# A change to a kernel

A Trainium2 kernel in raw Bass. Each change is traced through the code before it is run; then its result is given, and at the end why.

## The inputs

From the reference program:

~~~python
kernel_name = 'mk_prb_d1_jaxref_r8_2837e1'
~~~

The reference program's inputs, by name, type and shape:

~~~text
L0_attn_hidden_states: float32 [8, 512, 128]
L0_attn_Wq: float32 [128, 128]
L0_attn_bq: float32 [128]
L0_attn_Wk: float32 [128, 128]
L0_attn_bk: float32 [128]
L0_attn_Wv: float32 [128, 128]
L0_attn_bv: float32 [128]
L0_attn_Wo: float32 [128, 128]
L0_attn_bo: float32 [128]
L0_attn_Wpk: float32 [128, 128]
L0_attn_bpk: float32 [128]
L0_attn_Wpq: float32 [128, 128]
L0_attn_bpq: float32 [128]
L0_attn_rel_emb: float32 [64, 128]
L0_attn_ln_g: float32 [128]
L0_attn_ln_b: float32 [128]
L0_ffn_router_w: float32 [8, 128]
L0_ffn_w1_w: float32 [8, 512, 128]
L0_ffn_w1_b: float32 [8, 512]
L0_ffn_w2_w: float32 [8, 128, 512]
L0_ffn_w2_b: float32 [8, 128]
L0_ffn_wg_w: float32 [8, 512, 128]
L0_ffn_wg_b: float32 [8, 512]
~~~

## The kernel

This version passes the check below. Parts that the changes do not touch are left out, as marked.

~~~python
from contextlib import ExitStack
import numpy as np
import concourse.bass as bass
# ... lines 4 to 9 stand in the diff
P = 128
B, S, H = 8, 512, 128
NH, HD = 16, 8
NT = S // P
SPAN = 32
NPOS = 2 * SPAN
E, F = 8, 512
NF = F // P
EPS = 1e-5
SCALE = 1.0 / float(np.sqrt(np.float32(HD * 3)))
SEQ_A = (0, 0, 1, 1, 0, 2)
SEQ_B = (0, 1, 0, 1, 2, 0)
KR = len(SEQ_A) * HD
REC_ROWS = KR + 3
REC_Q, REC_K63, REC_K0, REC_K = 0, 1, 2, 3
BLK = 64
BAND_HI = 57
BAND_LO = 64
NB = BAND_HI + BAND_LO + 1
TAIL = 2 * BLK - 1 - BAND_LO
WROW = NB + TAIL
PITCH = 264
WIN = 3 * BLK
QOFF = BAND_LO - BAND_HI
KSTART = QOFF + TAIL
BW = S + 2 * BLK
GH = 4
NG = B * NH // GH
LAG = 3
def bucket_rows():
    rel = np.arange(-(S - 1), S)
    mid = SPAN // 2
    a = np.where((rel < mid) & (rel > -mid), mid - 1, np.abs(rel)).astype(np.float32)
    lg = np.ceil(np.log(a / np.float32(mid)) / np.float32(np.log((2 * SPAN - 1) / mid))
                 * np.float32(mid - 1)) + mid
    b = np.where(a <= mid, rel, lg * np.sign(rel)).astype(np.int32)
    return np.clip(b + SPAN, 0, NPOS - 1)
def constants():
    rows = bucket_rows()
    at = lambda delta: rows[delta + S - 1]
    assert all(at(d) == NPOS - 1 for d in range(BAND_HI + 1, S)) and all(at(-d) == 0 for d in range(BAND_LO, S))
    pick_k = np.zeros((NPOS, NB + 2), np.float32)
    pick_q = np.zeros((NPOS, NB + 2), np.float32)
    for t in range(NB):
        pick_k[at(BAND_HI - t), t] += 1
        pick_q[at(t - BAND_LO), t] += 1
# ... lines 56 to 60 left out
    headmask = (np.arange(H)[:, None] // HD == np.arange(NH)[None, :]).astype(np.float32)
    before = np.broadcast_to(np.tril(np.ones((E, E), np.float32), -1).reshape(1, E * E), (P, E * E))
    return {"ident": np.eye(P, dtype=np.float32), "pick_k": pick_k, "pick_q": pick_q,
            "headmask": headmask, "before": np.ascontiguousarray(before)}
def chain(eng, sem, base, total):
    count = [0]
    def step(ins, wait=True):
        count[0] += 1
        assert count[0] <= total
        ins.then_inc(sem, 1)
        if wait:
            eng.wait_ge(sem, base + count[0])
    return step
def wait_apart(eng, passed, *waits):
    for sem, value in waits:
        eng.wait_ge(sem, value)
    eng.sem_inc(passed, 1)
def build(nc, a):
    with ExitStack() as top:
        dram = lambda name, shape, dt=F32: nc.dram_tensor(name, shape, dt, kind="Internal").ap()
        scratch = {
            "rec": dram("rec", [B * NH, REC_ROWS, 4 * S], BF16),
            "tab": dram("tab", [NH, KR, 2 * NB], BF16),
            "xnt": dram("xnt", [B, P, S]),
            "gate": dram("gate", [E, B * S]),
            "val": dram("val", [B, P, NH * NT * HD]),
            "skew": dram("skew", [GH, 2, NT * P * PITCH]),
            "ctx": dram("ctx", [B, S, H]),
            "yt": dram("yt", [B, P, S]),
# ... lines 90 to 92 left out
        setup_and_project(nc, a, scratch, ident)
        experts(nc, a, scratch)
        attention(nc, scratch, ident)
        output(nc, a, scratch, ident)
def setup_and_project(nc, a, scratch, ident):
    rec, tab = scratch["rec"], scratch["tab"]
    with ExitStack() as ctx:
        sb = lambda name, shape, dt=F32: ctx.enter_context(nc.sbuf_tensor("a_" + name, shape, dt))
        psb = lambda name: ctx.enter_context(nc.psum_tensor("a_ps_" + name, [P, S], F32))
        sem = lambda name: ctx.enter_context(nc.semaphore("a_" + name))
        names = ["Wq", "Wk", "Wv", "Wpk", "Wpq"]
        w = {n: sb(n, [P, H]) for n in names}
        bc = {n: sb(n, [P, H]) for n in ("bv_bc", "bpk_bc", "bpq_bc", "g_bc", "b_bc")}
        col = {n: sb(n, [P, 1]) for n in ("bq", "bk")}
        router = sb("router", [P, E])
        before = sb("before", [P, E * E])
        headmask = sb("headmask", [P, NH])
        pick = {n: sb(n, [NPOS, NB + 2]) for n in ("pick_k", "pick_q")}
        rel = sb("rel", [NPOS, H])
# ... lines 112 to 117 left out
        re = sb("re", [NPOS, H])
        ret = sb("ret", [P, NPOS])
        pos = sb("pos", [NPOS, 2, H])
# ... lines 121 to 125 left out
        x = sb("x", [P, NT, H])
        xn = sb("xn", [P, NT, H])
        xnt = sb("xnt", [P, S])
# ... lines 129 to 135 left out
        lg, ex, pr, sel, gt = (sb(n, [P, NT, E]) for n in ("lg", "ex", "pr", "sel", "gt"))
        big = sb("big", [P, NT, E, E])
        eq = sb("eq", [P, NT, E, E])
        mx, sm = sb("mx", [P, NT]), sb("sm", [P, NT])
        gts = sb("gts", [NT * E, P])
        ps_x, ps_q, ps_k, ps_v, ps_l, ps_w, ps_g = (psb(n) for n in "xqkvlwg")
        loaded, inited, xloaded, stored, ones_ready = (sem(n) for n in
                                                       ("loaded", "inited", "xloaded", "stored", "ones_ready"))
        dch, rstd_in, rstd_out, xn_ready = sem("dch"), sem("rstd_in"), sem("rstd_out"), sem("xn_ready")
        xnt_ps, xnt_ready, qk_ps, vl_ps, k_ready, far_ps, far_out = (sem(n) for n in (
            "xnt_ps", "xnt_ready", "qk_ps", "vl_ps", "k_ready", "far_ps", "far_out"))
        X_ready, high, rest, middle, low = (sem(n) for n in ("X_ready", "high", "rest", "middle", "low"))
        fhigh, frest, fmiddle, flow = (sem(n) for n in ("fhigh", "frest", "fmiddle", "flow"))
        val_ready, lg_ready, ex_ready, gt_ready, gt_ps, gts_ready = (sem(n) for n in (
            "val_ready", "lg_ready", "ex_ready", "gt_ready", "gt_ps", "gts_ready"))
        re_ready, ret_ps, ret_ready, pos_ps, pos_ready, tab_ps, tab_ready = (sem(n) for n in (
            "re_ready", "ret_ps", "ret_ready", "pos_ps", "pos_ready", "tab_ps", "tab_ready"))
        srstd_in, srstd_out, tables = sem("srstd_in"), sem("srstd_out"), sem("tables")
        sch, passed = sem("sch"), sem("passed")
        loads = [(ident[:, :], a["ident"]), (router[:, :], a["router_t"]), (before[:, :], a["before"]),
                 (headmask[:, :], a["headmask"]), (rel[:, :], a["rel_emb"])]
        loads += [(w[n][:, :], a[n]) for n in names]
        loads += [(bc[n][:, :], a[n]) for n in bc]
        loads += [(col[n][:, :], a[n + "_col"]) for n in col]
        loads += [(pick[n][:, :], a[n]) for n in pick]
        NLOAD = 16 * len(loads)
# ... lines 162 to 166 left out
        def _(sp):
            for dst, src in loads:
                sp.dma_start(dst, src).then_inc(loaded, 16)
            sp.wait_ge(ones_ready, 2)
            for slot in range(GH):
                for term in range(2):
                    dst = scratch["skew"][slot, term].rearrange("(t p c) -> p t c", t=NT, p=P)
                    sp.dma_start(dst, zeros[:, :].rearrange("p (t c) -> p t c", t=NT)).then_inc(inited, 16)
# ... lines 175 to 182 left out
            with sp.Fori(0, B) as b:
                sp.dma_start(x[:, :, :], a["x"][bass.ds(b, 1)].rearrange("o (t p) c -> p (o t) c", p=P)
                             ).then_inc(xloaded, 16)
                rec_b = rec[bass.ds(b * NH, NH)]
                sp.wait_ge(xnt_ready, b + 1)
                sp.dma_start(scratch["xnt"][bass.ds(b, 1)].rearrange("o p s -> (o p) s"), xnt[:, :]).then_inc(stored, 16)
                sp.wait_ge(val_ready, b + 1)
                sp.dma_start(scratch["val"][bass.ds(b, 1)].rearrange("o p c -> (o p) c"),
                             val[:, :, :, :].rearrange("p h t d -> p (h t d)")).then_inc(stored, 16)
                sp.wait_ge(gts_ready, b + 1)
                sp.dma_start(scratch["gate"][:, bass.ds(b * S, S)].rearrange("e (t k) -> t e k", t=NT),
# ... lines 194 to 199 left out
                wait_apart(sp, passed, (low, b + 1))
                for g in range(6):
                    rows = slice(g * HD, (g + 1) * HD)
# ... lines 203 to 205 left out
                wait_apart(sp, passed, (stored, (b + 1) * (16 * STORES)))
            sp.wait_ge(inited, 16 * (n_init + n_tab))
        @block.gpsimd
        def _(pool):
# ... lines 210 to 215 left out
            with pool.Fori(0, B) as b:
# ... lines 217 to 219 left out
        def _(pe):
            pe.wait_ge(loaded, NLOAD)
# ... lines 222 to 224 left out
            nc.tensor.matmul(ps_q[0:NPOS, 0:H], ret[:, :], w["Wpk"][:, :], start=True, stop=True)
            nc.tensor.matmul(ps_k[0:NPOS, 0:H], ret[:, :], w["Wpq"][:, :], start=True, stop=True).then_inc(pos_ps, 1)
# ... lines 227 to 230 left out
            with pe.Fori(0, B) as b:
                pe.wait_ge(xn_ready, b + 1)
                for t in range(NT):
                    last = nc.tensor.transpose(ps_x[:, t * P:(t + 1) * P], xn[:, t, :], ident[:, :])
                last.then_inc(xnt_ps, 1)
                pe.wait_ge(xnt_ready, b + 1)
                for t in range(NT):
                    tok = xnt[:, t * P:(t + 1) * P]
                    nc.tensor.matmul(ps_l[:, t * E:(t + 1) * E], tok, router[:, :], start=True, stop=True)
                    last = nc.tensor.matmul(ps_v[:, t * H:(t + 1) * H], tok, w["Wv"][:, :], start=True, stop=True)
                last.then_inc(vl_ps, 1)
                nc.tensor.matmul(ps_k[:, :], w["Wk"][:, :], xnt[:, :], start=True, stop=True)
                nc.tensor.matmul(ps_q[:, :], w["Wq"][:, :], xnt[:, :], start=True, stop=True).then_inc(qk_ps, 1)
# ... lines 244 to 247 left out
                nc.tensor.transpose(ps_g[0:NT * E, 0:P], gt[:, :, :].rearrange("p t e -> p (t e)"),
                                    ident[:, :]).then_inc(gt_ps, 1)
        @block.scalar
        def _(act):
            act.wait_ge(ret_ps, 1)
            nc.scalar.activation(ret[:, :], ps_x[:, 0:NPOS], ACT.Copy).then_inc(ret_ready, 1)
            act.wait_ge(tables, 5)
            with act.Fori(0, B) as b:
                act.wait_ge(xnt_ps, b + 1)
                nc.scalar.activation(xnt[:, :], ps_x[:, :], ACT.Copy).then_inc(xnt_ready, 1)
# ... lines 258 to 260 left out
                nc.scalar.activation(X[:, REC_K, :], ps_k[:, :], ACT.Identity, bias=col["bk"][:, :]).then_inc(k_ready, 1)
                nc.scalar.activation(X[:, REC_Q, :], ps_q[:, :], ACT.Identity, bias=col["bq"][:, :])
                nc.scalar.activation(X[:, REC_K63, :], ps_k[:, :], ACT.Identity, bias=bk63[:, :])
                nc.scalar.activation(X[:, REC_K0, :], ps_k[:, :], ACT.Identity, bias=bk0[:, :]).then_inc(X_ready, 1)
                act.wait_ge(X_ready, b + 1)
                nc.scalar.activation(XP[:, 0], X[:, :, :], ACT.Copy).then_inc(high, 1)
                act.wait_ge(far_ps, b + 1)
                nc.scalar.activation(far[:, :], ps_w[0:2 * NH, :], ACT.Copy).then_inc(far_out, 1)
                act.wait_ge(far_out, b + 1)
                nc.scalar.activation(farp[:, 0, :], far[:, :], ACT.Copy).then_inc(fhigh, 1)
                act.wait_ge(rest, b + 1)
                nc.scalar.activation(XP[:, 1], XR[:, :, :], ACT.Copy).then_inc(middle, 1)
                act.wait_ge(frest, b + 1)
                nc.scalar.activation(farp[:, 1, :], farr[:, :], ACT.Copy).then_inc(fmiddle, 1)
                act.wait_ge(gt_ps, b + 1)
                nc.scalar.activation(gts[:, :], ps_g[0:NT * E, 0:P], ACT.Copy).then_inc(gts_ready, 1)
                act.wait_ge(stored, (b + 1) * (16 * STORES))
        @block.vector
        def _(dve):
            def rstd(step, rows, cols, sent, returned, back):
                v, y, t1, t2, out = (m[0:rows, 0:cols] for m in (vv, r0, r1, r2, rs))
                dve.wait_ge(returned, back)
                step(nc.vector.tensor_tensor(t1, y, y, ALU.mult))
                step(nc.vector.tensor_tensor(t2, t1, v, ALU.mult))
                step(nc.vector.tensor_scalar(t1, t2, -0.5, 1.5, ALU.mult, ALU.add))
                step(nc.vector.tensor_tensor(out, t1, y, ALU.mult))
            dve.wait_ge(loaded, NLOAD)
# ... lines 288 to 292 left out
            step(nc.vector.tensor_scalar(re[:, :], rel[:, :], mv[0:NPOS, 0, 0:1], rs[0:NPOS, 0:1], ALU.subtract, ALU.mult))
            step(nc.vector.tensor_tensor(re[:, :], re[:, :], bc["g_bc"][0:NPOS, :], ALU.mult))
            nc.vector.tensor_tensor(re[:, :], re[:, :], bc["b_bc"][0:NPOS, :], ALU.add).then_inc(re_ready, 1)
            dve.wait_ge(pos_ps, 1)
            nc.vector.tensor_tensor(pos[:, 0, :], ps_q[0:NPOS, 0:H], bc["bpk_bc"][0:NPOS, :], ALU.add)
            nc.vector.tensor_tensor(pos[:, 1, :], ps_k[0:NPOS, 0:H], bc["bpq_bc"][0:NPOS, :], ALU.add).then_inc(pos_ready, 1)
# ... lines 299 to 303 left out
            step(nc.vector.tensor_tensor(tabr[:, :, :], diffs, tabp[:, 0], ALU.subtract))
            step(nc.vector.tensor_copy(tabp[:, 1], tabr[:, :, :]))
            nc.vector.tensor_tensor(tabp[:, 2], tabr[:, :, :], tabp[:, 1], ALU.subtract).then_inc(tables, 1)
            nc.vector.tensor_tensor(bk63[:, :], col["bk"][:, :], tabf[:, 0, NB:NB + 1], ALU.add).then_inc(tables, 1)
            nc.vector.tensor_tensor(bk0[:, :], col["bk"][:, :], tabf[:, 0, NB + 1:NB + 2], ALU.add).then_inc(tables, 1)
            for f in range(2):
                nc.vector.tensor_scalar(wfar[:, f, :], headmask[:, :], tabf[:, 1, NB + f:NB + f + 1], None,
                                        ALU.mult).then_inc(tables, 1)
            dve.wait_ge(tables, 5)
            L = 20
            with dve.Fori(0, B) as b:
                step = chain(dve, dch, b * L, L)
                dve.wait_ge(xloaded, (b + 1) * 16)
                for t in range(NT):
                    step(nc.vector.bn_stats(st[:, t, :], x[:, t, :]), wait=False)
                wait_apart(dve, passed, (dch, b * L + NT))
                for t in range(NT):
                    step(nc.vector.bn_aggr(mv[:, t, :], st[:, t, :]), wait=t == NT - 1)
                nc.vector.tensor_scalar_add(vv[:, :], mv[:, :, 1], EPS).then_inc(rstd_in, 1)
                rstd(step, P, NT, rstd_in, rstd_out, b + 1)
                for t in range(NT):
                    ins = nc.vector.tensor_scalar(xn[:, t, :], x[:, t, :], mv[:, t, 0:1], rs[:, t:t + 1],
                                                  ALU.subtract, ALU.mult)
                ins.then_inc(xn_ready, 1)
                dve.wait_ge(vl_ps, b + 1)
                step(nc.vector.tensor_reduce(mx[:, :], ps_l[:, 0:NT * E].rearrange("p (t e) -> p t e", e=E), AX, ALU.max))
                nc.vector.tensor_tensor(lg[:, :, :], ps_l[:, 0:NT * E].rearrange("p (t e) -> p t e", e=E),
                                        mx[:, :].unsqueeze(2).to_broadcast([P, NT, E]), ALU.subtract).then_inc(lg_ready, 1)
                nc.vector.tensor_tensor(val[:, :, :, :].rearrange("p h t d -> p t h d"),
                                        ps_v[:, :].rearrange("p (t h d) -> p t h d", t=NT, h=NH),
                                        bc["bv_bc"][:, :].rearrange("p (h d) -> p h d", h=NH).unsqueeze(1).to_broadcast(
                                            [P, NT, NH, HD]), ALU.add).then_inc(val_ready, 1)
                dve.wait_ge(ex_ready, b + 1)
                step(nc.vector.tensor_reduce(sm[:, :], ex[:, :, :], AX, ALU.add))
                step(nc.vector.reciprocal(mx[:, :], sm[:, :]))
                step(nc.vector.tensor_tensor(pr[:, :, :], ex[:, :, :], mx[:, :].unsqueeze(2).to_broadcast([P, NT, E]), ALU.mult))
                other = pr[:, :, :].unsqueeze(2).to_broadcast([P, NT, E, E])
                own = pr[:, :, :].unsqueeze(3).to_broadcast([P, NT, E, E])
                nc.vector.tensor_tensor(big[:, :, :, :], other, own, ALU.is_gt)
                step(nc.vector.tensor_tensor(eq[:, :, :, :], other, own, ALU.is_equal))
                flat = lambda m: m[:, :, :, :].rearrange("p t e f -> p t (e f)")
                step(nc.vector.tensor_tensor(flat(eq), flat(eq), before[:, :].unsqueeze(1).to_broadcast([P, NT, E * E]), ALU.mult))
                step(nc.vector.tensor_tensor(big[:, :, :, :], big[:, :, :, :], eq[:, :, :, :], ALU.add))
                step(nc.vector.tensor_reduce(sel[:, :, :], big[:, :, :, :], AX, ALU.add))
                nc.vector.scalar_tensor_tensor(out=gt[:, :, :], in0=sel[:, :, :], scalar=2.0, in1=pr[:, :, :],
                                               op0=ALU.is_lt, op1=ALU.mult).then_inc(gt_ready, 1)
                dve.wait_ge(high, b + 1)
                nc.vector.tensor_tensor(XR[:, :, :], X[:, :, :], XP[:, 0], ALU.subtract).then_inc(rest, 1)
                dve.wait_ge(fhigh, b + 1)
                nc.vector.tensor_tensor(farr[:, :], far[:, :], farp[:, 0, :], ALU.subtract).then_inc(frest, 1)
                dve.wait_ge(middle, b + 1)
                nc.vector.tensor_tensor(XP[:, 2], XR[:, :, :], XP[:, 1], ALU.subtract).then_inc(low, 1)
                dve.wait_ge(fmiddle, b + 1)
                nc.vector.tensor_tensor(farp[:, 2, :], farr[:, :], farp[:, 1, :], ALU.subtract).then_inc(flow, 1)
                dve.wait_ge(stored, (b + 1) * (16 * STORES))
def experts(nc, a, scratch):
    with ExitStack() as ctx:
# ... lines 361 to 470 stand in the diff
        sb = lambda name, shape, dt=F32: ctx.enter_context(nc.sbuf_tensor("c_" + name, shape, dt))
        psb = lambda name: ctx.enter_context(nc.psum_tensor("c_ps_" + name, [P, S], F32))
        sem = lambda name: ctx.enter_context(nc.semaphore("c_" + name))
        recs = [sb(f"rec{i}", [REC_ROWS, GH, 4 * S], BF16) for i in range(2)]
        tabs = [sb(f"tab{i}", [KR, GH, 2 * NB], BF16) for i in range(2)]
        terms = [sb(f"terms{i}", [P, 2, NT, WROW]) for i in range(2)]
        wide = [sb(f"wide{j}", [P, 2, NT, BW]) for j in range(GH)]
        prob = sb("prob", [P, 4, S])
        probt = [sb(f"probt{i}", [P, GH, NT, S]) for i in range(2)]
        low = sb("low", [P, 16])
        rsum = sb("rsum", [P, GH, NT])
        rinv = [sb(f"rinv{i}", [P, GH, NT]) for i in range(2)]
        vin = sb("vin", [P, GH * NT, HD])
        vz = sb("vz", [P, GH * NT, 32])
        osb = sb("osb", [P, S])
        cout = sb("cout", [P, NT, GH * HD])
        ps_c, ps_o = psb("c"), psb("o")
        ps_s = [psb(f"s{i}") for i in range(4)]
        ps_t = [psb(f"t{i}") for i in range(2)]
        rec_in = [sem(f"rec_in{i}") for i in range(2)]
        rk_in = [sem(f"rk_in{i}") for i in range(2)]
        skew_out = [sem(f"skew_out{j}") for j in range(GH)]
        skew_in = [sem(f"skew_in{j}") for j in range(GH)]
        cleared, corners, v_in, v_ready, ctx_out = (sem(n) for n in ("cleared", "corners", "v_in", "v_ready", "ctx_out"))
        cq_ps, ck_ps, cq_sb, ck_sb, tails = sem("cq_ps"), sem("ck_ps"), sem("cq_sb"), sem("ck_sb"), sem("tails")
        s_ready, m_ready, p_ready, t_ready = sem("s_ready"), sem("m_ready"), sem("p_ready"), sem("t_ready")
        evac = {"dve": sem("evac_dve"), "act": sem("evac_act")}
        pv_done, o_sb, o_t, c_ready = sem("pv_done"), sem("o_sb"), sem("o_t"), sem("c_ready")
        r_ready, passed = sem("r_ready"), sem("passed")
        TILES = GH * NT
        on_dve = [t for t in range(TILES) if t % NT == 1]
        on_act = [t for t in range(TILES) if t not in on_dve]
        PV_AT = (2, 4, 6, 8)
        OUT_AT, FLIP_AT, NORM_AT = 9, 11, 12
        def evacuated(eng, g, t):
            who, mine = ("dve", on_dve) if t in on_dve else ("act", on_act)
            eng.wait_ge(evac[who], g * len(mine) + mine.index(t) + 1)
        def after(G):
            return G[0] + 1, 1 - G[1]
        def before(G):
            return G[0] - 1, 1 - G[1]
# ... lines 512 to 515 left out
        def groups(eng, run):
            run((0, 0), True, False)
            run((1, 1), False, False)
            with eng.Fori(1, NG // 2 - 1) as u:
# ... lines 520 to 523 left out
        def reused(eng, sem, value):
            if not isinstance(value, int) or value > 0:
                eng.wait_ge(sem, value)
        block = ctx.enter_context(nc.Block())
        @block.sync
        def _(sp):
            def load_rec(G):
                g, side = G
                mine = rec[bass.ds(g * GH, GH)].rearrange("h r c -> r h c")
                into = recs[side]
                hg = g % (NH // GH)
                sp.dma_start(tabs[side][:, :, :], tab[bass.ds(hg * GH, GH)].rearrange("h r c -> r h c")).then_inc(rec_in[side], 16)
                sp.dma_start(into[:, :, 0:S], mine[:, :, 0:S]).then_inc(rec_in[side], 16)
                sp.dma_start(into[0:KR, :, 3 * S:4 * S], mine[0:KR, :, 3 * S:4 * S]).then_inc(rec_in[side], 16)
                sp.dma_start(into[:, :, S:3 * S], mine[:, :, S:3 * S]).then_inc(rk_in[side], 16)
            def read_skew(G, j, fresh=False):
                g = G[0]
                if not fresh:
                    wait_apart(sp, passed, (s_ready, (g - 1) * TILES + (j + 1) * NT))
                    wait_apart(sp, passed, (m_ready, (g - 1) * TILES + (j + 1) * NT))
                wait_apart(sp, passed, (skew_out[j], (g + 1) * 32))
                for half in range(2):
                    for term in range(2):
                        flat = skew[j, term]
                        src = bass.AP(flat.tensor, flat.offset + half * BLK * PITCH + term * KSTART,
                                      [[PITCH, BLK], [P * PITCH, NT], [1, WIN]])
                        whole = wide[j][half * BLK:(half + 1) * BLK, term, :, :]
                        dst = bass.AP(whole.tensor, whole.offset + half * BLK,
                                      [list(whole.ap[0]), [BW + P, NT], [1, WIN]])
                        sp.dma_start(dst, src).then_inc(skew_in[j], 16)
            def load_v(G):
                g = G[0]
                b, hg = g // (NH // GH), g % (NH // GH)
                sp.dma_start(vin[:, :, :], scratch["val"][bass.ds(b, 1), :, bass.ds(hg * (GH * NT * HD), GH * NT * HD)]
                             .rearrange("o p (c d) -> (o p) c d", d=HD)).then_inc(v_in, 16)
            def store_ctx(g):
                b, hg = g // (NH // GH), g % (NH // GH)
                dst = scratch["ctx"][bass.ds(b, 1), :, bass.ds(hg * (GH * HD), GH * HD)]
                sp.wait_ge(c_ready, g + 1)
                sp.dma_start(dst.rearrange("o (t p) c -> p (o t) c", p=P), cout[:, :, :]).then_inc(ctx_out, 16)
# ... lines 564 to 569 left out
            def run(G, first, last):
                g = G[0]
                for j in range(GH):
                    if j == GH - 1 and not (isinstance(g, int) and g >= NG - 2):
                        wait_apart(sp, passed, (s_ready, (g + 1) * TILES))
                        load_rec(after(after(G)))
                    if not last or j + 3 < GH:
                        if first and j == 0:
                            sp.wait_ge(cleared, GH)
                        read_skew(*ahead(G, j, 3), fresh=first and j == 0)
                    if j == 1:
                        if not first:
                            wait_apart(sp, passed, (v_ready, g + 1))
                        load_v(G)
                    if j == 3 and not first:
# ... lines 585 to 589 left out
        def _(pool):
            for m in wide:
                for i in range(NT):
                    nc.gpsimd.memset(m[:, 1, i, i * P:i * P + BLK], 0.0)
                    ins = nc.gpsimd.memset(m[:, 1, i, i * P + WIN:i * P + WIN + BLK], 0.0)
                ins.then_inc(corners, 1)
            nc.gpsimd.memset(vz[:, :, :], 0.0).then_inc(v_ready, 1)
            pool.wait_ge(v_ready, 1)
            def tail(G, j):
                n = G[0] * GH + j
                m = terms[j % 2]
                wait_apart(pool, passed, (cq_sb, n + 1))
                nc.gpsimd.tensor_copy(m[:, 0, :, NB:WROW], m[:, 0, :, NB - 1:NB].to_broadcast([P, NT, TAIL])).then_inc(tails, 1)
                wait_apart(pool, passed, (ck_sb, n + 1))
                nc.gpsimd.tensor_copy(m[:, 1, :, 0:TAIL], m[:, 1, :, TAIL:TAIL + 1].to_broadcast([P, NT, TAIL])).then_inc(tails, 1)
            def write_skew(G, j, fresh=False):
                g = G[0]
                wait_apart(pool, passed, (tails, (g * GH + j + 1) * 2))
                if not fresh:
                    wait_apart(pool, passed, (skew_in[j], g * 64))
                for half in range(2):
                    flat = skew[j, 0]
                    dst = bass.AP(flat.tensor, flat.offset + half * BLK * PITCH + QOFF,
                                  [[PITCH + 1, BLK], [P * PITCH, 2 * NT], [1, WROW]])
                    rows = slice(half * BLK, (half + 1) * BLK)
                    pool.dma_start(dst, terms[j % 2][rows, :, :, :].rearrange("p a t c -> p (a t) c")).then_inc(skew_out[j], 16)
# ... lines 616 to 618 left out
            def run(G, first, last):
                g = G[0]
                for j in range(GH):
                    if j == 3:
                        wait_apart(pool, passed, (v_in, (g + 1) * 16), *([] if first else [(pv_done, g)]))
                        nc.gpsimd.tensor_copy(vz[:, :, 0:HD], vin[:, :, :]).then_inc(v_ready, 1)
                    if not last:
# ... lines 626 to 629 left out
        def _(pe):
            def content_terms(G, j, first_ever=False):
                g, side = G
                if not first_ever:
                    pe.wait_ge(ck_sb, g * GH + j)
                if j == 0:
                    pe.wait_ge(rec_in[side], (g - side) * 24 + 48)
                for i in range(NT):
                    last = nc.tensor.matmul(ps_c[:, i * NB:(i + 1) * NB], recs[side][0:KR, j, i * P:(i + 1) * P],
                                            tabs[side][:, j, 0:NB], start=True, stop=True)
                last.then_inc(cq_ps, 1)
            def key_terms(G, j):
                g, side = G
                pe.wait_ge(cq_sb, g * GH + j + 1)
                for i in range(NT):
                    last = nc.tensor.matmul(ps_c[:, i * NB:(i + 1) * NB], recs[side][0:KR, j, 3 * S + i * P:3 * S + (i + 1) * P],
                                            tabs[side][:, j, NB:2 * NB], start=True, stop=True)
                last.then_inc(ck_ps, 1)
            def scores(G, t, reuse):
                j, i = divmod(t, NT)
                g, side = G
                r, k = recs[side][:, j, :], wide[j]
# ... lines 652 to 654 left out
                if i == 0:
                    if j == 0:
                        pe.wait_ge(rk_in[side], (g - side) * 8 + 16)
# ... lines 658 to 662 left out
                at = BLK + i * P
                nc.tensor.matmul(out[:, 0:edge], q, r[:, S:S + edge], start=True, stop=False, skip_group_check=True)
                if i < NT - 1:
# ... lines 666 to 670 left out
                    nc.tensor.matmul(out[BLK:P, edge:far], k[:, 1, i + 1, at + BLK:at + P], ident[:, 0:BLK],
                                     start=False, stop=False, skip_group_check=True)
                if i > 0:
                    nc.tensor.matmul(out[0:BLK, i * P - BLK:i * P], k[:, 1, i - 1, at:at + BLK],
                                     ident[:, BLK:P], start=False, stop=False, skip_group_check=True)
                nc.tensor.matmul(out[:, i * P:edge], k[:, 1, i, at:at + P], ident[:, :], is_transpose=True,
                                 start=False, stop=True, skip_group_check=True).then_inc(s_ready, 1)
            def transposes(G, t, reuse):
# ... lines 679 to 682 left out
                for kt in range(NT):
                    last = nc.tensor.transpose(ps_t[t % 2][:, kt * P:(kt + 1) * P], prob[:, t % 4, kt * P:(kt + 1) * P], ident[:, :])
                last.then_inc(t_ready, 1)
            def weigh_values(G, kt):
                g, side = G
# ... lines 688 to 692 left out
                for j in range(GH):
                    out = nc.tensor.matmul(ps_o[32 * j:32 * j + 32, :], vz[:, j * NT + kt, :], probt[side][:, j, kt, :],
# ... lines 695 to 697 left out
            def flip_sums(g):
                pe.wait_ge(o_sb, g + 1)
                for i in range(NT):
                    ins = nc.tensor.transpose(ps_o[:, i * P:(i + 1) * P], osb[:, i * P:(i + 1) * P], ident[:, :])
                ins.then_inc(o_t, 1)
# ... lines 703 to 707 left out
            def run(G, first, last):
                for t in range(TILES):
                    j, i = divmod(t, NT)
                    if i == 1 and not last:
                        content_terms(after(G), j)
                    if i == 2 and not last:
                        key_terms(after(G), j)
                    if t + LAG < TILES:
                        scores(G, t + LAG, not (first and t + LAG < 4))
                    elif not last:
                        scores(after(G), t + LAG - TILES, True)
                    transposes(G, t, not (first and t < 2))
                    if not first:
# ... lines 721 to 729 left out
        def _(dve):
# ... lines 731 to 745 left out
            def lowest(G, t):
                j, i = divmod(t, NT)
# ... lines 748 to 751 left out
                wait_apart(dve, passed, *waits)
                s = ps_s[t % 4][:, :]
                nc.vector.tensor_tensor_reduce(out=s, in0=s, in1=wide[j][:, 0, i, BLK:BLK + S], scale=-SCALE, scalar=3.0e38,
                                               op0=ALU.add, op1=ALU.min, accum_out=low[:, t:t + 1]).then_inc(m_ready, 1)
            def take_transposes(G, t):
                g, side = G
                dve.wait_ge(t_ready, g * TILES + t + 1)
                j, i = divmod(t, NT)
                nc.vector.tensor_copy(probt[side][:, j, :, i * P:(i + 1) * P], ps_t[t % 2][:, :].rearrange("p (k q) -> p k q", k=NT)
                                      ).then_inc(evac["dve"], 1)
            def invert(G, j):
                g, side = G
                dve.wait_ge(p_ready, g * TILES + (j + 1) * NT)
                nc.vector.reciprocal(rinv[side][:, j, :], rsum[:, j, :]).then_inc(r_ready, 1)
            def normalise(G):
                g, side = G
# ... lines 768 to 770 left out
                nc.vector.tensor_tensor(cout[:, :, :].rearrange("p t (j d) -> p t j d", j=GH),
                                        ps_o[:, :].rearrange("p (t j d) -> p t j d", t=NT, j=GH)[:, :, :, 0:HD],
                                        rinv[side][:, :, :].rearrange("p j t -> p t j").unsqueeze(3).to_broadcast([P, NT, GH, HD]),
                                        ALU.mult).then_inc(c_ready, 1)
# ... lines 775 to 779 left out
            def run(G, first, last):
                g = G[0]
                for t in range(TILES):
                    j, i = divmod(t, NT)
                    if i == 1 and not last:
                        take_content(after(G), j)
                    if i == 2 and not last:
# ... lines 787 to 789 left out
                    elif not last:
                        lowest(after(G), t + LAG - TILES)
                    if t in on_dve:
                        if not first and t == on_dve[0]:
                            reused(dve, pv_done, g - 1)
                        take_transposes(G, t)
                    if i == 0:
                        if j == 1 and not first:
# ... lines 798 to 800 left out
                        elif not first:
                            invert(before(G), GH - 1)
                    if t == NORM_AT and not first:
# ... lines 804 to 808 left out
        def _(act):
            def exponentiate(G, t, reuse):
                j, i = divmod(t, NT)
# ... lines 812 to 815 left out
                nc.scalar.activation(prob[:, t % 4, :], ps_s[t % 4][:, :], ACT.Exp, bias=low[:, t:t + 1], scale=-1.0,
# ... lines 817 to 819 left out
            def take_sums(g):
                act.wait_ge(pv_done, g + 1)
                reused(act, o_t, g)
                nc.scalar.activation(osb[:, :], ps_o[:, :], ACT.Copy).then_inc(o_sb, 1)
            def run(G, first, last):
                g, side = G
                for t in range(TILES):
                    j, i = divmod(t, NT)
                    if t + LAG < TILES:
                        exponentiate(G, t + LAG, not (first and t + LAG < 4))
                    elif not last:
                        exponentiate(after(G), t + LAG - TILES, True)
                    if t in on_act:
                        act.wait_ge(t_ready, g * TILES + t + 1)
                        if not first and t == on_act[0]:
                            reused(act, pv_done, g - 1)
                        nc.scalar.activation(probt[side][:, j, :, i * P:(i + 1) * P],
                                             ps_t[t % 2][:, :].rearrange("p (k q) -> p k q", k=NT), ACT.Copy).then_inc(evac["act"], 1)
                    if t == OUT_AT and not first:
# ... lines 839 to 841 left out
def output(nc, a, scratch, ident):
    with ExitStack() as ctx:
        sb = lambda name, shape, dt=F32: ctx.enter_context(nc.sbuf_tensor("d_" + name, shape, dt))
        psb = lambda name: ctx.enter_context(nc.psum_tensor("d_ps_" + name, [P, S], F32))
        sem = lambda name: ctx.enter_context(nc.semaphore("d_" + name))
        wo = sb("wo", [P, H])
        cin = [sb(f"cin{i}", [P, NT, H]) for i in range(2)]
        yt = [sb(f"yt{i}", [P, S]) for i in range(2)]
# ... lines 850 to 854 left out
        w_in, c_t, ct_ready, r_ready, res_ready = (sem(n) for n in ("w_in", "c_t", "ct_ready", "r_ready", "res_ready"))
        ins_ = [sem(f"in{i}") for i in range(2)]
        outs = [sem(f"out{i}") for i in range(2)]
# ... lines 858 to 860 left out
        def _(sp):
            sp.dma_start(wo[:, :], a["Wo"]).then_inc(w_in, 16)
            def load(b, i):
                one = bass.ds(b, 1)
                sp.dma_start(cin[i][:, :, :], scratch["ctx"][one].rearrange("o (t p) c -> p (o t) c", p=P)).then_inc(ins_[i], 16)
                sp.dma_start(yt[i][:, :], scratch["yt"][one].rearrange("o p s -> (o p) s")).then_inc(ins_[i], 16)
                sp.dma_start(x[i][:, :, :], a["x"][one].rearrange("o (t p) c -> p (o t) c", p=P)).then_inc(ins_[i], 16)
            def store(b, i):
                sp.wait_ge(res_ready, b + 1)
                sp.dma_start(a["out"][bass.ds(b, 1)].rearrange("o (t p) c -> p (o t) c", p=P), res[i][:, :, :]).then_inc(outs[i], 16)
# ... lines 871 to 880 left out
        def _(pe):
            pe.wait_ge(w_in, 16)
            with pe.Fori(0, N2) as u:
                for i in range(2):
                    pe.wait_ge(ins_[i], (u + 1) * 48)
                    for t in range(NT):
                        ins = nc.tensor.transpose(ps_c[i][:, t * P:(t + 1) * P], cin[i][:, t, :], ident[:, :])
                    ins.then_inc(c_t, 1)
                    pe.wait_ge(ct_ready, u * 2 + i + 1)
                    for t in range(NT):
                        at = slice(t * P, (t + 1) * P)
                        nc.tensor.matmul(ps_r[i][:, at], ct[:, at], wo[:, :], start=True, stop=False, skip_group_check=True)
                        ins = nc.tensor.matmul(ps_r[i][:, at], yt[i][:, at], ident[:, :], start=False, stop=True,
                                               is_transpose=True, skip_group_check=True)
                    ins.then_inc(r_ready, 1)
        @block.scalar
        def _(act):
            with act.Fori(0, N2) as u:
                for i in range(2):
                    act.wait_ge(c_t, u * 2 + i + 1)
                    nc.scalar.activation(ct[:, :], ps_c[i][:, :], ACT.Copy).then_inc(ct_ready, 1)
        @block.vector
        def _(dve):
            def add(b, i):
                dve.wait_ge(r_ready, b + 1)
                nc.vector.tensor_tensor(res[i][:, :, :], ps_r[i][:, :].rearrange("p (t c) -> p t c", t=NT), x[i][:, :, :],
                                        ALU.add).then_inc(res_ready, 1)
# ... lines 908 to 940 left out
~~~

## The check

Each version is built for the chip and then run in the instruction-level simulator with its race detector on. The run must end, and the outputs must be finite and agree with the reference within bounds. A version can fail by a data race, a semaphore race, a deadlock, NaN or inf, wrong values, a read of memory that it has not written, or a refusal by the build. The simulator fills memory that was never written with NaN and refuses most reads of bytes that still belong to an earlier tile. The race detector takes semaphore waits and drains, with what follows from them, as order. Queue order serves between TensorE's matmuls and transposes, except in the row-tile case below; on another engine it does not order a compute instruction's write after an earlier compute instruction's read, whatever the distance. It also counts as data races, when nothing orders them, two engines on one PSUM bank and 32-partition quadrant, reads included; two matmuls from different row tiles of one tiling mode into one bank and quadrant; and two Pool instructions in which different Q7 cores both read or both write the same 16 partitions, the cores being counted from each operand's start partition. A wait on an engine's compute instruction covers its earlier compute instructions. Most reads of SBUF or PSUM bytes last written under another tensor's name are refused, padding included.

## Change 1, to the kernel above

~~~diff
--- before.py
+++ after.py
@@ -4,6 +4,7 @@
 from concourse import mybir
 F32 = mybir.dt.float32
 BF16 = mybir.dt.bfloat16
+F32R = mybir.dt.float32r
 ALU = mybir.AluOpType
 ACT = mybir.ActivationFunctionType
 AX = mybir.AxisListType.X
@@ -361,110 +362,182 @@
         sb = lambda name, shape, dt=F32: ctx.enter_context(nc.sbuf_tensor("m_" + name, shape, dt))
         psb = lambda name: ctx.enter_context(nc.psum_tensor("m_ps_" + name, [P, S], F32))
         sem = lambda name: ctx.enter_context(nc.semaphore("m_" + name))
-        wg, w1 = sb("wg", [P, E, F]), sb("w1", [P, E, F])
-        w2 = sb("w2", [P, E, NF, H])
+        raw = [sb(f"raw{i}", [P, E * F // 2]) for i in range(2)]
+        wg, w1, w2 = (sb(n, [P, 2, E * F], F32R) for n in ("wg", "w1", "w2"))
         bg, b1 = sb("bg", [P, E, NF]), sb("b1", [P, E, NF])
         b2, bo = sb("b2", [P, E]), sb("bo", [P, 1])
         zero = sb("zero", [P, S])
-        xnt = sb("xnt", [P, S])
-        gate = sb("gate", [P, E, S])
+        xnt = [sb(f"xnt{i}", [P, S]) for i in range(2)]
+        xp = [sb(f"xp{i}", [P, 2, S], F32R) for i in range(2)]
+        gate = [sb(f"gate{i}", [P, E, S]) for i in range(2)]
         ge = sb("ge", [P, 2, S])
         h = sb("h", [P, 2, S])
+        hp = sb("hp", [P, 2, 2, S], F32R)
         part = sb("part", [P, 2, S])
-        acc = sb("acc", [P, S])
+        acc = [sb(f"acc{i}", [P, S]) for i in range(2)]
         ps_g = [psb(f"g{i}") for i in range(2)]
         ps_u = [psb(f"u{i}") for i in range(2)]
         ps_y = [psb(f"y{i}") for i in range(2)]
-        loaded, xloaded, ys = sem("loaded"), sem("xloaded"), sem("ys")
+        loaded = sem("loaded")
+        raw_in = [sem(f"raw_in{i}") for i in range(2)]
+        x_in = [sem(f"x_in{i}") for i in range(2)]
+        ys = [sem(f"ys{i}") for i in range(2)]
+        w_high, w_low, x_high, x_low, h_high, h_low = (sem(n) for n in ("w_high", "w_low", "x_high", "x_low", "h_high", "h_low"))
         zeroed, acc_set = sem("zeroed"), sem("acc_set")
         g_ready, u_ready, ge_ready, h_ready = sem("g_ready"), sem("u_ready"), sem("ge_ready"), sem("h_ready")
         part_ready, summed = sem("part_ready"), sem("summed")
         h_used, passed = sem("h_used"), sem("passed")
-        loads = [(wg[:, :, :], a["wg_t"]), (w1[:, :, :], a["w1_t"]), (w2[:, :, :, :], a["w2_t"]),
-                 (bg[:, :, :], a["bg_t"]), (b1[:, :, :], a["b1_t"]), (b2[:, :], a["b2_t"]), (bo[:, :], a["bo_col"])]
+        loads = [(bg[:, :, :], a["bg_t"]), (b1[:, :, :], a["b1_t"]), (b2[:, :], a["b2_t"]), (bo[:, :], a["bo_col"])]
+        HALF = E * F // 2
+        halves = [(w, src, i) for w, src in ((wg, a["wg_t"].rearrange("p e f -> p (e f)")),
+                                             (w1, a["w1_t"].rearrange("p e f -> p (e f)")),
+                                             (w2, a["w2_t"].rearrange("p e n d -> p (e n d)"))) for i in range(2)]
+        PASSES = ((0, 0), (0, 1), (1, 0))
         block = ctx.enter_context(nc.Block())
         K = E * NF
         @block.sync
         def _(sp):
-            for dst, src in loads:
-                sp.dma_start(dst, src).then_inc(loaded, 16)
-            with sp.Fori(0, B) as b:
-                sp.dma_start(xnt[:, :], scratch["xnt"][bass.ds(b, 1)].rearrange("o p s -> (o p) s")).then_inc(xloaded, 16)
-                sp.dma_start(gate[:, :, :], scratch["gate"][:, bass.ds(b * S, S)].unsqueeze(0).to_broadcast([P, E, S])
-                             ).then_inc(xloaded, 16)
-                sp.wait_ge(summed, (b + 1) * E)
-                sp.dma_start(scratch["yt"][bass.ds(b, 1)].rearrange("o p s -> (o p) s"), acc[:, :]).then_inc(ys, 16)
-                wait_apart(sp, passed, (ys, (b + 1) * 16))
+            for n, (w, src, i) in enumerate(halves):
+                if n >= 2:
+                    sp.wait_ge(w_low, n - 1)
+                sp.dma_start(raw[n % 2][:, :], src[:, i * HALF:(i + 1) * HALF]).then_inc(raw_in[n % 2], 16)
+                if n == 1:
+                    for dst, src in loads:
+                        sp.dma_start(dst, src).then_inc(loaded, 16)
+            def load(b, side):
+                sp.dma_start(xnt[side][:, :], scratch["xnt"][bass.ds(b, 1)].rearrange("o p s -> (o p) s")).then_inc(x_in[side], 16)
+                sp.dma_start(gate[side][:, :, :], scratch["gate"][:, bass.ds(b * S, S)].unsqueeze(0).to_broadcast([P, E, S])
+                             ).then_inc(x_in[side], 16)
+            def store(b, side):
+                wait_apart(sp, passed, (summed, (b + 1) * E))
+                sp.dma_start(scratch["yt"][bass.ds(b, 1)].rearrange("o p s -> (o p) s"), acc[side][:, :]).then_inc(ys[side], 16)
+            load(0, 0)
+            load(1, 1)
+            with sp.Fori(0, B // 2 - 1) as u:
+                for side in range(2):
+                    store(u * 2 + side, side)
+                    load(u * 2 + side + 2, side)
+            for side in range(2):
+                store(B - 2 + side, side)
+                sp.wait_ge(ys[side], 16 * (B // 2))
         @block.tensor
         def _(pe):
-            pe.wait_ge(loaded, 16 * len(loads))
-            with pe.Fori(0, B) as b:
-                pe.wait_ge(xloaded, (b + 1) * 32)
-                def up(k):
-                    e, f = divmod(k, NF)
-                    at = slice(f * P, (f + 1) * P)
-                    if k >= 2:
-                        pe.wait_ge(ge_ready, b * K + k - 1)
-                    nc.tensor.matmul(ps_g[k % 2][:, :], wg[:, e, at], xnt[:, :], start=True, stop=True).then_inc(g_ready, 1)
-                    if k >= 2:
-                        pe.wait_ge(h_ready, b * K + k - 1)
-                    nc.tensor.matmul(ps_u[k % 2][:, :], w1[:, e, at], xnt[:, :], start=True, stop=True).then_inc(u_ready, 1)
-                def down(k):
-                    e, f = divmod(k, NF)
-                    if f == 0 and e >= 2:
-                        pe.wait_ge(part_ready, b * E + e - 1)
-                    pe.wait_ge(h_ready, b * K + k + 1)
-                    nc.tensor.matmul(ps_y[e % 2][:, :], w2[:, e, f, :], h[:, k % 2, :], start=f == 0, stop=f == NF - 1
-                                     ).then_inc(h_used, 1)
-                up(0)
-                for k in range(1, K):
-                    up(k)
-                    down(k - 1)
-                down(K - 1)
+            pe.wait_ge(w_low, len(halves))
+            with pe.Fori(0, B // 2) as u:
+                for side in range(2):
+                    b = u * 2 + side
+                    def product(out, left, right, first=True, last=True):
+                        for n, (p, q) in enumerate(PASSES):
+                            ins = nc.tensor.matmul(out, left[p], right[q], start=first and n == 0,
+                                                   stop=last and n == len(PASSES) - 1)
+                        return ins
+                    def up(k):
+                        e, f = divmod(k, NF)
+                        at = slice(e * F + f * P, e * F + (f + 1) * P)
+                        x = [xp[side][:, p, :] for p in range(2)]
+                        if k == 0:
+                            pe.wait_ge(x_low, b + 1)
+                        if k >= 2:
+                            pe.wait_ge(ge_ready, b * K + k - 1)
+                        product(ps_g[k % 2][:, :], [wg[:, p, at] for p in range(2)], x).then_inc(g_ready, 1)
+                        if k >= 2:
+                            pe.wait_ge(h_ready, b * K + k - 1)
+                        product(ps_u[k % 2][:, :], [w1[:, p, at] for p in range(2)], x).then_inc(u_ready, 1)
+                    def down(k):
+                        e, f = divmod(k, NF)
+                        at = slice(k * H, (k + 1) * H)
+                        if f == 0 and e >= 2:
+                            pe.wait_ge(part_ready, b * E + e - 1)
+                        pe.wait_ge(h_low, b * K + k + 1)
+                        product(ps_y[e % 2][:, :], [w2[:, p, at] for p in range(2)], [hp[:, k % 2, p, :] for p in range(2)],
+                                f == 0, f == NF - 1).then_inc(h_used, 1)
+                    up(0)
+                    up(1)
+                    for k in range(2, K):
+                        down(k - 2)
+                        up(k)
+                    down(K - 2)
+                    down(K - 1)
         @block.scalar
         def _(act):
+            for n, (w, src, i) in enumerate(halves):
+                act.wait_ge(raw_in[n % 2], 16 * (n // 2 + 1))
+                nc.scalar.activation(w[:, 0, i * HALF:(i + 1) * HALF], raw[n % 2][:, :], ACT.Copy).then_inc(w_high, 1)
             act.wait_ge(loaded, 16 * len(loads))
-            with act.Fori(0, B) as b:
-                for k in range(K):
-                    e, f = divmod(k, NF)
-                    act.wait_ge(g_ready, b * K + k + 1)
-                    if k >= 2:
-                        act.wait_ge(h_ready, b * K + k - 1)
-                    nc.scalar.activation(ge[:, k % 2, :], ps_g[k % 2][:, :], ACT.Gelu, bias=bg[:, e, f:f + 1]).then_inc(ge_ready, 1)
+            with act.Fori(0, B // 2) as u:
+                for side in range(2):
+                    b = u * 2 + side
+                    act.wait_ge(x_in[side], (u + 1) * 32)
+                    nc.scalar.activation(xp[side][:, 0, :], xnt[side][:, :], ACT.Copy).then_inc(x_high, 1)
+                    def high(k):
+                        act.wait_ge(h_ready, b * K + k + 1)
+                        if k >= 2:
+                            act.wait_ge(h_used, b * K + k - 1)
+                        nc.scalar.activation(hp[:, k % 2, 0, :], h[:, k % 2, :], ACT.Copy).then_inc(h_high, 1)
+                    for k in range(K):
+                        e, f = divmod(k, NF)
+                        act.wait_ge(g_ready, b * K + k + 1)
+                        if k >= 2:
+                            act.wait_ge(h_ready, b * K + k - 1)
+                        nc.scalar.activation(ge[:, k % 2, :], ps_g[k % 2][:, :], ACT.Gelu, bias=bg[:, e, f:f + 1]).then_inc(ge_ready, 1)
+                        if k >= 1:
+                            high(k - 1)
+                    high(K - 1)
         @block.vector
         def _(dve):
+            for n, (w, src, i) in enumerate(halves):
+                dve.wait_ge(w_high, n + 1)
+                nc.vector.tensor_tensor(w[:, 1, i * HALF:(i + 1) * HALF], raw[n % 2][:, :], w[:, 0, i * HALF:(i + 1) * HALF],
+                                        ALU.subtract).then_inc(w_low, 1)
             dve.wait_ge(loaded, 16 * len(loads))
-            with dve.Fori(0, B) as b:
-                for k in range(K):
-                    e, f = divmod(k, NF)
-                    dve.wait_ge(ge_ready, b * K + k + 1)
-                    dve.wait_ge(u_ready, b * K + k + 1)
-                    if k >= 2:
-                        dve.wait_ge(h_used, b * K + k - 1)
-                    nc.vector.scalar_tensor_tensor(out=h[:, k % 2, :], in0=ps_u[k % 2][:, :], scalar=b1[:, e, f:f + 1],
-                                                   in1=ge[:, k % 2, :], op0=ALU.add, op1=ALU.mult).then_inc(h_ready, 1)
-                    if f == 1 and e >= 1 or k == K - 1:
-                        for d in ([e - 1] if f == 1 else [e]):
-                            dve.wait_ge(h_used, b * K + (d + 1) * NF)
-                            if d == 0:
-                                dve.wait_ge(xloaded, (b + 1) * 32)
-                            if d >= 2:
-                                dve.wait_ge(summed, b * E + d - 1)
-                            nc.vector.scalar_tensor_tensor(out=part[:, d % 2, :], in0=ps_y[d % 2][:, :], scalar=b2[:, d:d + 1],
-                                                           in1=gate[:, d, :], op0=ALU.add, op1=ALU.mult).then_inc(part_ready, 1)
+            with dve.Fori(0, B // 2) as u:
+                for side in range(2):
+                    b = u * 2 + side
+                    dve.wait_ge(x_high, b + 1)
+                    nc.vector.tensor_tensor(xp[side][:, 1, :], xnt[side][:, :], xp[side][:, 0, :], ALU.subtract).then_inc(x_low, 1)
+                    def low(k):
+                        dve.wait_ge(h_high, b * K + k + 1)
+                        nc.vector.tensor_tensor(hp[:, k % 2, 1, :], h[:, k % 2, :], hp[:, k % 2, 0, :], ALU.subtract).then_inc(h_low, 1)
+                    def gated(d):
+                        dve.wait_ge(h_used, b * K + (d + 1) * NF)
+                        if d == 0:
+                            dve.wait_ge(x_in[side], (u + 1) * 32)
+                        if d >= 2:
+                            dve.wait_ge(summed, b * E + d - 1)
+                        nc.vector.scalar_tensor_tensor(out=part[:, d % 2, :], in0=ps_y[d % 2][:, :], scalar=b2[:, d:d + 1],
+                                                       in1=gate[side][:, d, :], op0=ALU.add, op1=ALU.mult).then_inc(part_ready, 1)
+                    for k in range(K):
+                        e, f = divmod(k, NF)
+                        dve.wait_ge(ge_ready, b * K + k + 1)
+                        dve.wait_ge(u_ready, b * K + k + 1)
+                        if k >= 2:
+                            dve.wait_ge(h_low, b * K + k - 1)
+                        nc.vector.scalar_tensor_tensor(out=h[:, k % 2, :], in0=ps_u[k % 2][:, :], scalar=b1[:, e, f:f + 1],
+                                                       in1=ge[:, k % 2, :], op0=ALU.add, op1=ALU.mult).then_inc(h_ready, 1)
+                        if k >= 1:
+                            low(k - 1)
+                        if f == 2 and e >= 1:
+                            gated(e - 1)
+                    low(K - 1)
+                    gated(E - 1)
         @block.gpsimd
         def _(pool):
             nc.gpsimd.memset(zero[:, :], 0.0).then_inc(zeroed, 1)
             pool.wait_ge(zeroed, 1)
             pool.wait_ge(loaded, 16 * len(loads))
-            with pool.Fori(0, B) as b:
-                nc.gpsimd.tensor_scalar(acc[:, :], zero[:, :], bo[:, :], None, ALU.add).then_inc(acc_set, 1)
+            def add_up(b, side):
+                nc.gpsimd.tensor_scalar(acc[side][:, :], zero[:, :], bo[:, :], None, ALU.add).then_inc(acc_set, 1)
                 pool.wait_ge(acc_set, b + 1)
                 for e in range(E):
                     pool.wait_ge(part_ready, b * E + e + 1)
-                    nc.gpsimd.tensor_tensor(acc[:, :], acc[:, :], part[:, e % 2, :], ALU.add).then_inc(summed, 1)
+                    nc.gpsimd.tensor_tensor(acc[side][:, :], acc[side][:, :], part[:, e % 2, :], ALU.add).then_inc(summed, 1)
                     pool.wait_ge(summed, b * E + e + 1)
-                pool.wait_ge(ys, (b + 1) * 16)
+            for side in range(2):
+                add_up(side, side)
+            with pool.Fori(1, B // 2) as u:
+                for side in range(2):
+                    wait_apart(pool, passed, (ys[side], u * 16))
+                    add_up(u * 2 + side, side)
 def attention(nc, scratch, ident):
     rec, tab, skew = scratch["rec"], scratch["tab"], scratch["skew"]
     with ExitStack() as ctx:
~~~

### Trace

1. Hunks in order.
   - `F32R` is added.
   - Weights become `[P, 2, E*F]` in F32R, filled from staging buffers `raw0/raw1`. `xnt`, `gate` and `acc` get two sides; `xp` and `hp` are new high/low pairs.
   - Semaphores `raw_in[2]`, `x_in[2]`, `ys[2]` and `w_/x_/h_ high/low` are added; `xloaded` goes away.
   - SP prefetches two batches. PE does three passes per product and runs `down` two steps behind.
   - ACT makes high parts, DVE makes low parts, and `gated` moves to f == 2.
   - Pool's `acc` is double-sided, with `ys[side]` waited at the start of a trip.

2. Space. Weights are 3 x 32 KiB = 96. Then raw 16, gate 32, xnt 4, xp 8, hp 8, zero 2, ge 4, h 4, part 4 and acc 4 give 182 KiB, plus under 1 KiB of biases and `ident`. The Trainium skill's SBUF page leaves about 208 KiB, so this fits. PSUM holds six banks of 2 KiB, each `[P, 512]` fp32. Fits.

3. Weight staging. Does DMA n = 2 overwrite `raw[0]` too early? It waits `w_low >= 1`. DVE's first subtraction waited `w_high >= 1`, so both readers are done. ACT at n = 2 waits `raw_in[0] >= 32`, and the second +16 can only start after ACT passed 16. The last, n = 5, waits `w_low >= 4`, which covers n = 3 in `raw[1]`. PE waits `w_low >= 6`. `w[:, 0]` is written by ACT before DVE reads it. No fault here.

4. Numbers. The product is high·high + high·low + low·high, and only low·low is dropped. Both operand parts are written by ACT or DVE as F32R. Where the F32R write of the high part rounds, the low part takes up the rest. `start` is set only on the first of 3 passes in `up`, and in `down` only at f = 0, n = 0. Each open group has its own bank: `ps_g`, `ps_u` and `ps_y[e % 2]` are distinct. The sums stand.

5. SP loop. Loads 0 and 1 are issued ahead; u = 0..2 store 0..5 and load 2..7; the tail stores 6 and 7. Load b+2 overwrites `gate[side]` and `xnt[side]` after `summed >= (b+1)*8`. That follows all eight `part_ready` of batch b, hence DVE's last `gate` read and ACT's `xnt` read. `x_in[side]` reaches 32(u+1) with no later increment possible before its waiters pass. `ys[side]` ends at 64, matching `16 * (B // 2)`. Pool rewrites `acc[side]` in trip u after `ys[side] >= u*16`. Clean.

6. PE against ACT and DVE inside a batch. At k = 2, `down(0)` waits `h_low >= 1`, which DVE gives after its k = 1 product. Then `up(2)` waits `ge_ready >= 1` and `h_ready >= 1`. At k = 8, `down(8)` comes later, before `up(10)`, and waits `part_ready >= 1`; `gated(0)` is on DVE at k = 6, waiting `h_used >= 4`, which `down(3)` gives before `up(5)`. At the end, `gated(7)` waits `h_used >= 32`, with `down(31)` issued after `h_low` 32. No cycle of waits appears.

7. Reuse of `h` and `hp`. DVE writes `h[0]` at k = 2 after `h_low >= 1`, and that low step follows ACT's high read. ACT's `hp` write at k = 2 waits `h_used >= 1`; DVE's low write follows `h_high`, which carries that order. Across batches, `up(0)` waits `x_low >= b+1`. This follows DVE's earlier work and, through `x_high`, ACT's earlier work. `ps_g[0]`, `ps_u[0]`, `ps_y[0]` and `ge[0]` are thereby covered. `xp[side]` is rewritten after `x_in[side]`, whose load followed batch b-2's sums and so PE's reads. All ordered.

8. What replaces the order that the removed `xloaded` wait gave to `part`? In the old code load b came after `summed >= b*E`, so `dve.wait_ge(xloaded, (b + 1) * 32)` at d = 0 meant Pool had read every part of batch b-1. The new line is `if d == 0: dve.wait_ge(x_in[side], (u + 1) * 32)`.
   - Batch 1: `load(1, 1)` is issued before any wait on `summed`, so `x_in[1] >= 32` says nothing of Pool.
   - Batch 2: `load(2, 0)` follows `store(0, 0)`, i.e. `summed >= 8`. Batch 1's parts, counts 9 to 16, are not included.

9. The pair itself. In batch 0, Pool reads `part[:, 0, :]` at e = 6 and raises `summed` to 7, then reads `part[:, 1, :]` at e = 7 and raises it to 8. DVE's last `summed` wait in batch 0 is in `gated(7)`: `b*E + d - 1 = 6`. In batch 1, `gated(0)` writes `part[:, 0, :]`, and `if d >= 2` skips the wait; `gated(1)` writes `part[:, 1, :]` likewise. The first wait, at d = 2, asks `summed >= 9`, too late for both.

10. Can another route carry Pool's progress to DVE before batch 1, d = 0? Pool increments `zeroed`, `acc_set`, `summed` and `passed`. `zeroed` and `acc_set` are waited only by Pool, `passed` by nobody. `summed` is waited by SP, Pool and DVE. SP passes it on only through loads of later batches and through `ys`, which DVE never waits. PE waits `w_low`, `x_low`, `ge_ready`, `h_ready`, `part_ready` and `h_low`; none comes from Pool. ACT waits `x_in[1] >= 32`, ungated. No path exists. Batch 1's first part comes about six k-steps into the batch, so Pool has likely finished in time and values would be right, yet distance is not order. A middle trip, batch 4, has the same gap: `load(4, 0)` knows only `summed >= 24`, and the reads needed are 31 and 32.

11. Weighing. Weights, numbers, loads and deadlock closed on their lines. The unordered write of `part` over Pool's last two reads of the previous batch is present on every schedule and first arises at batch 1. A refusal by the builder over F32R operands is a small residual risk. The forecast is a data race on `part`.

Verdict before the run: it fails with a data race (chance of passing: 6 in 100).

### Result

The version failed with a data race.

~~~text
RaceCondition: Single-core race (core 0)
WRITE(m_part) without proper synchronization with prior op READ(m_part) which is Pool instruction #27, but this WRITE is only synchronized with Pool instructions through #26.
Prior Instruction I-2696 :  PL TensorTensor wait:S[m_part_ready]>=7 out=[dt.float32@m_acc0_set:[[512, 128], [1, 512]]] in=[dt.float32@m_acc0_set:[[512, 128], [1, 512]], dt.float32@m_part_set:[[1024, 128], [1, 512]]] op=AluOpType.add  update:S[m_summed]++1
Current Instruction I-2431 : DVE TensorScalarPtr wait:S[m_x_in1]>=R[DVE_tmp_2131] out=[dt.float32@m_part_set:[[1024, 128], [1, 512]]] in=[dt.float32@m_ps_y0_set:[[512, 128], [1, 512]], dt.float32@m_b2_set:[[8, 128], [1, 1]], dt.float32@m_gate1_set:[[4096, 128], [1, 512]]] op0=AluOpType.add reverse0=False op1=AluOpType.mult reverse1=False apply_transpose=False is_tensor_scalar_addr=False is_scalar_tensor_tensor=True is_tensor_tensor_scan=False negate_second_output=False  update:S[m_part_ready]++1
~~~

## Trying a fix

Step 9 found it. `part_ready>=7` marks Pool's batch 0 read at e = 6; `x_in1`, `gate1` and `ps_y0` mark DVE's `gated(0)` of batch 1. A wait for `b * E` sums at d = 0 also covers the same gap at d = 1.

~~~diff
--- before.py
+++ after.py
@@ -503,4 +503,5 @@
                         if d == 0:
                             dve.wait_ge(x_in[side], (u + 1) * 32)
+                            dve.wait_ge(summed, b * E)
                         if d >= 2:
                             dve.wait_ge(summed, b * E + d - 1)
~~~

In batch b the wait counts all sums of earlier batches, so both halves of `part` have been read; later parts keep their own wait. Batch 0 asks for 0 and passes. Pool needs only parts already given and a store two batches back, so no cycle closes. No space is added. The other cross-batch reuses recount as ordered; a fault hidden behind the first is the remaining risk. Chance of passing: 92 in 100.

The patched version passed the check.

The pass confirms that the wait for `b * E` closes the race and brings no deadlock in the simulator; the patched version was not run on a chip. This cures the fault and keeps the prefetch. It gives up a small overlap: at d = 0 slot 0 needs only Pool's e = 6 read, yet the wait also asks for the e = 7 add. A wait for `b * E - 1` there and `b * E` at d = 1 would be tighter, with batch 0 excepted. That form was not tried.

## Why change 1 failed

A write that must follow another engine's read needs an order that semaphore waits or drains carry, directly or through other engines; the check does not take likely timing as order. Before the change, load b was issued after `sp.wait_ge(summed, (b + 1) * E)` of the previous batch, so the wait on `xloaded` vouched for Pool as well. The Trainium skill's architecture page calls unsynchronised access to shared memory a real hazard. On a chip DVE could overwrite a part before Pool had read it if Pool lagged far enough; the distance of about six k-steps makes that look unlikely, but this was not measured.

The trace in hindsight. The forecast of a data race on `part` was right. Steps 8 to 10 decided it, and they hold: the load no longer follows Pool's last adds, the remaining `summed` waits miss them, and no other route exists. The doubt of step 11 over F32R operands is settled as far as the build goes, since the program reached the simulator. The pass of the patched version agrees with steps 2 to 7 on space, values and waits. The message names only the pair at batch 1; the same gap at batches 2 and 4 follows from the code.

To carry over. When loads are prefetched into two sides, check each wait on a load for a second duty: it may also have ordered a buffer that was not doubled per batch, here `part`, against another engine's last reads or writes of the previous batch.
